# A change to a kernel

A Trainium2 kernel in Tile. Each change is traced through the code before it is run; then its result is given, and at the end why.

## The inputs

From the reference program:

~~~python
kernel_name = 'mk_gnn_preln_d1_gnn_r8_fca230'
_drawn_inputs = setup_inputs
def setup_inputs(seed: int=0):
    np.random.seed(seed)
    _w = jnp.asarray
    def _rec_inputs():
        import jax
        import jax.numpy as jnp
        _gk = jax.random.key(seed)
        x = -0.000202 + 1 * jax.random.normal(jax.random.fold_in(_gk, 1), (6250, 64), jnp.float32)
        _s = jax.random.randint(jax.random.fold_in(_gk, 2), (100000,), 0, 6250, jnp.int32)
        _d = jax.random.randint(jax.random.fold_in(_gk, 3), (100000,), 0, 6250, jnp.int32)
        _loop = jnp.arange(6250, dtype=jnp.int32)
        src = jnp.concatenate([_s, _d, _loop])
        dst = jnp.concatenate([_d, _s, _loop])
        _o = jnp.argsort(dst, stable=True)
        src = src[_o]
        dst = dst[_o]
        edge_attr_64 = -5.16925e-05 + 1.00005 * jax.random.normal(jax.random.fold_in(_gk, 11), (206250, 64), jnp.float32)
        return (x, src, dst, edge_attr_64)
    x, src, dst, edge_attr_64 = _rec_inputs()
    def _L0_gnn_setup():
        import jax, jax.numpy as jnp
        import numpy as np
        N_NODES = 12500
        N_EDGES = 200000
        D = 64
        key = jax.random.key(seed)
        ks = jax.random.split(key, 7)
        x = jax.random.normal(ks[0], (N_NODES, D), dtype=jnp.float32)
        edge_index = jax.random.randint(ks[1], (2, N_EDGES), 0, N_NODES, dtype=jnp.int64)
        edge_attr = jax.random.normal(ks[2], (N_EDGES, D), dtype=jnp.float32)
        s = 1.0 / np.sqrt(D)
        W1 = jax.random.normal(ks[3], (D, D), dtype=jnp.float32) * s
        b1 = jnp.zeros((D,), dtype=jnp.float32)
        W2 = jax.random.normal(ks[4], (D, D), dtype=jnp.float32) * s
        b2 = jnp.zeros((D,), dtype=jnp.float32)
        return {'x': x, 'edge_index': edge_index, 'edge_attr': edge_attr, 'W1': W1, 'b1': b1, 'W2': W2, 'b2': b2}
    _L0_gnn_all = _L0_gnn_setup()
    _L0_gnn_in = {k: v for k, v in _L0_gnn_all.items() if k in ('W1', 'b1', 'W2', 'b2')}
    del _L0_gnn_all
    return {'x': x, 'src': src, 'dst': dst, 'edge_attr_64': edge_attr_64, 'L0_gnn_W1': _L0_gnn_in['W1'], 'L0_gnn_b1': _L0_gnn_in['b1'], 'L0_gnn_W2': _L0_gnn_in['W2'], 'L0_gnn_b2': _L0_gnn_in['b2']}
def setup_inputs(seed=0):
    import zlib
    import numpy as np
    out = dict(_drawn_inputs(seed))
    spreads = {'L0_gnn_b1': (0.0, 0.8), 'L0_gnn_b2': (0.0, 0.8)}
    factors = {}
    for name, (base, spread) in spreads.items():
        noise = np.random.default_rng([zlib.crc32(name.encode()), seed]).standard_normal(out[name].shape)
        drawn = base * np.exp(spread * noise) if base else spread * noise
        out[name] = jnp.asarray(drawn.astype(out[name].dtype))
    for name, factor in factors.items():
        out[name] = (out[name] * factor).astype(out[name].dtype)
    return out
~~~

## The kernel

This version passes the check below.

~~~python
from contextlib import ExitStack
import concourse.bass as bass
import concourse.tile as tile
from concourse import mybir
from concourse.bass import ds
from concourse.masks import make_identity
from concourse._compat import with_exitstack
F32 = mybir.dt.float32
I32 = mybir.dt.int32
I16 = mybir.dt.int16
BF16 = mybir.dt.bfloat16
F16 = mybir.dt.float16
AF = mybir.ActivationFunctionType
ALU = mybir.AluOpType
AX = mybir.AxisListType
DVE = mybir.EngineType.DVE
N, E, D = 6250, 206250, 64
P = 128
G = 6
GE = P * G
NG = E // GE
TE = E - NG * GE
TP, TG = 71, 6
assert TP * TG == TE
TJ = 3
TD = TJ * P - (TE - P)
C = NG * G
CT = TJ + 1
CP = C + G
W = 32
WB = 512
R = 4
NB = N // (P * R)
TN = N - NB * P * R
EPS = 1e-5
LOOK = 12
AHEAD = 9
LAG = 2
AB = 4
RV = 16
H = 3
PP, RR = 128, 49
NP = PP * RR
assert (PP - 1) * RR < N <= NP
LASTR = N - (PP - 1) * RR
PARTS, BB = 24, 2
S = 32
J = P // S
assert PARTS * BB == RR - 1 and PP == P and PARTS % J == 0
Q = PARTS * S // P
XH = 25
CUTS = [0, 13, 25, 37, 49]
assert CUTS[-1] == RR and XH in CUTS
RAW = 3
F0 = 5
SETS = 3
RG = 2 * SETS
HEAD, PERIOD = 2 * RG - 1, 4 * RG - 1
assert (NG + 1 - F0 - HEAD) % PERIOD == 0
WHOLE = [F0 + RG - 1] + list(range(F0 + HEAD + 2 * RG - 1, NG + 1, PERIOD))
UNITS = []
for g in range(F0, NG + 1):
    UNITS.append((g, G - H))
    if g in WHOLE:
        UNITS.append((g, 0))
U = len(UNITS)
KS = U // 2
assert U % (2 * RG) == 0
NCH = KS // SETS
CC = SETS * 2 * H
ROUND = 1.5 * 2 ** 23
BIAS, STEP = 4096, 512
CHECKS = [NG // 4, NG // 2, 3 * NG // 4, NG - 6]
READY = [min(NG, -(-E * P * R * (c + 1) // (N * GE)) + 1) for c in range(NB)]
@with_exitstack
def kernel_body(
    ctx: ExitStack,
    tc: tile.TileContext,
    x: bass.AP,
    src_main: bass.AP,
    src_tail: bass.AP,
    dst_main: bass.AP,
    dst_tail: bass.AP,
    edge_attr: bass.AP,
    w1: bass.AP,
    b1: bass.AP,
    w2: bass.AP,
    b2: bass.AP,
    out: bass.AP,
):
    nc = tc.nc
    ctx.enter_context(tc.manual_schedule())
    const = ctx.enter_context(tc.tile_pool(name="const", bufs=1))
    edge = ctx.enter_context(tc.tile_pool(name="edge", bufs=LOOK))
    work = ctx.enter_context(tc.tile_pool(name="work", bufs=2))
    rank = ctx.enter_context(tc.tile_pool(name="rank", bufs=2))
    dram = ctx.enter_context(tc.tile_pool(name="dram", bufs=1, space=bass.MemoryType.DRAM))
    psum = ctx.enter_context(tc.tile_pool(name="psum", bufs=2, space=bass.MemoryType.PSUM))
    src_sb = const.tile([P, CP], I32, name="src_sb")
    dst_sb = const.tile([P, CP], I32, name="dst_sb")
    FIRST = (F0 + HEAD) * G
    nc.sync.dma_start(out=src_sb[:, :FIRST], in_=src_main[:, :FIRST])
    ln_stack = ExitStack()
    lnp = ln_stack.enter_context(tc.tile_pool(name="ln", bufs=2))
    assert (PP - 1) * RR + XH <= N
    xs = [lnp.tile([PP, n, D], F32, name=f"x{i}", bufs=1) for i, n in enumerate((XH, RR - XH))]
    def x_rows(r, n):
        i = r // XH
        return xs[i][:, r - i * XH:r - i * XH + n]
    eps_sb = const.tile([P, 1], F32, name="eps_sb")
    nc.vector.memset(eps_sb, EPS)
    def x_load(eng, p0, p1, r0, r1, n0):
        i = r0 // XH
        eng.dma_start(out=xs[i][p0:p1, r0 - i * XH:r1 - i * XH].rearrange("p r d -> p (r d)"),
                      in_=bass.AP(tensor=x.tensor, offset=x.offset + n0 * D,
                                  ap=[[RR * D, p1 - p0], [1, (r1 - r0) * D]]))
    low = 112
    x_load(nc.scalar, PP - 1, PP, XH, LASTR, (PP - 1) * RR + XH)
    x_load(nc.scalar, PP - 1, PP, LASTR, RR, 0)
    x_load(nc.sync, 0, PP, 0, XH, 0)
    x_load(nc.sync, 0, low, XH, RR, XH)
    x_load(nc.sync, low, PP - 1, XH, RR, low * RR + XH)
    nc.sync.dma_start(out=dst_sb[:, :C], in_=dst_main)
    nc.sync.dma_start(out=src_sb[:, FIRST:C], in_=src_main[:, FIRST:])
    warm = const.tile([P, 1], F32, name="warm")
    nc.scalar.activation(warm, eps_sb, AF.Sqrt)
    def tail_load(t_sb, tail):
        flat = tail.rearrange("p j -> (p j)")
        nc.sync.dma_start(out=t_sb[:, CP - CT:CP - 1], in_=flat[:TJ * P].rearrange("(p j) -> p j", j=TJ))
        nc.sync.dma_start(out=t_sb[:, CP - 1:], in_=flat[TE - P:].rearrange("(p j) -> p j", j=1))
    nc.vector.memset(src_sb[:, C:CP - CT], 0.0)
    nc.vector.memset(dst_sb[:, C:CP - CT], 0.0)
    w1_sb = const.tile([P, D], F32, name="w1_sb")
    w2_sb = const.tile([D, D], F32, name="w2_sb")
    b1_sb = const.tile([D, 1], F32, name="b1_sb")
    b2_sb = const.tile([P, D], F32, name="b2_sb")
    ident = lnp.tile([P, P], F32, name="ident", bufs=1)
    make_identity(nc, ident)
    slots = const.tile([P, W], F32, name="slots")
    nc.gpsimd.iota(slots, pattern=[[1, W]], base=1, channel_multiplier=0,
                   allow_small_or_imprecise_dtypes=True)
    ones = const.tile([P, P], F32, name="ones")
    nc.vector.memset(ones, 1.0)
    from0 = const.tile([P, S, H], F16, name="from0")
    nc.gpsimd.iota(from0, pattern=[[1, S], [0, H]], base=0, channel_multiplier=0, allow_small_or_imprecise_dtypes=True)
    ident_b = const.tile([P, P], BF16, name="ident_b")
    nc.vector.tensor_copy(ident_b, ident)
    ones_b = const.tile([P, P], F16, name="ones_b")
    nc.vector.memset(ones_b, 1.0)
    upper = const.tile([P, P], F16, name="upper")
    nc.gpsimd.affine_select(out=upper, in_=ones_b, compare_op=ALU.is_gt, fill=0.0, base=0,
                            pattern=[[1, P]], channel_multiplier=-1)
    ids = const.tile([P, Q], F32, name="ids")
    for j in range(J):
        nc.gpsimd.iota(ids[j * S:(j + 1) * S], pattern=[[STEP * J, Q]], base=BIAS + STEP * j,
                       channel_multiplier=1, allow_small_or_imprecise_dtypes=True)
    quarter = const.tile([P, 1], F32, name="quarter")
    for j in range(J):
        nc.vector.memset(quarter[j * S:(j + 1) * S], float(j))
    nodes_of = const.tile([P, BB + 1], F32, name="nodes_of")
    nc.gpsimd.iota(nodes_of, pattern=[[PP, BB + 1]], base=1, channel_multiplier=1, allow_small_or_imprecise_dtypes=True)
    hp = const.tile([PP, RR, 3, D], BF16, name="hp")
    h_rows = dram.tile([NP, D], F32, name="h_rows")
    z = const.tile([P, N + W], F32, name="z")
    zero = const.tile([P, 1], F32, name="zero")
    nc.vector.memset(zero, 0.0)
    nc.scalar.copy(z[D:], zero[D:].to_broadcast([P - D, N + W]))
    nc.vector.memset(z[:D, N:], 0.0)
    eas = [const.tile([P, 2 * G, D], F32, name=f"ea{i}") for i in range(LOOK)]
    def attr_load(ea, g):
        if g < NG:
            nc.sync.dma_start(out=ea.rearrange("p j d -> p (j d)"),
                              in_=edge_attr[g * GE:(g + 1) * GE, :].rearrange("(p j) d -> p (j d)", j=G))
        else:
            nc.sync.dma_start(out=ea[:, G - CT:G - 1].rearrange("p j d -> p (j d)"),
                              in_=edge_attr[C * P:(C + TJ) * P, :].rearrange("(p j) d -> p (j d)", j=TJ))
            nc.sync.dma_start(out=ea[:, G - 1, :], in_=edge_attr[E - P:, :])
    beats = []
    beat = mybir.DependencyInfo(mybir.DependencyClass.Sync, mybir.DependencyReason.ANTI)
    def gather(xg, idx, n, rows, behind=()):
        for j in range(n):
            it = nc.gpsimd.indirect_dma_start(
                out=xg[:, j, :], out_offset=None, in_=rows[:, :],
                in_offset=bass.IndirectOffsetOnAxis(ap=idx[:, j:j + 1], axis=0))
            if j >= n - len(behind):
                tc.add_manual_dep(it.ins, behind[j - n + len(behind)].ins.name, beat, reason="pace")
    def first_col(g):
        return 0 if g < NG else G - CT
    def is_whole(g):
        return g in WHOLE
    def pool_cols(g):
        return G if g < F0 else 0 if is_whole(g) else G - H
    def load(g, behind=()):
        ea = eas[g % LOOK]
        attr_load(ea[:, :G], g)
        lo, hi = first_col(g), pool_cols(g)
        if is_whole(g):
            return ea, None
        if g < F0:
            xg = lnp.tile([P, G, D], F32, name="xr", bufs=F0)
        else:
            xg = edge.tile([P, G - H, D], F32, name="xg")
        gather(xg[:, lo:], src_sb[:, g * G + lo:g * G + hi], hi - lo, x if g < RAW else h_rows, behind)
        return ea, xg
    loaded = [load(g) for g in range(RAW)]
    tail_load(dst_sb, dst_tail)
    tail_load(src_sb, src_tail)
    part = const.tile([P, NCH, CC], F16, name="part")
    node = const.tile([P, NCH, CC], F16, name="node")
    code = const.tile([P, NCH, CC], F32, name="code")
    assert PARTS <= S
    def from0_all(n):
        return from0[:, :n].unsqueeze(1).to_broadcast([P, RG, n, H])
    def over(t, n):
        return t.rearrange("p (g j) -> p g j", j=H).unsqueeze(2).to_broadcast([P, RG, n, H])
    def stretches(t_sb, c0, c1):
        n, g0 = (HEAD, F0) if c0 == 0 else (PERIOD, F0 + HEAD + (c0 - 2) // 4 * PERIOD)
        m = (n + 1) // 2
        t = t_sb[:, g0 * G:(g0 + (c1 - c0) * RG // (n + 1) * n) * G].rearrange("p (e g j) -> p e g j", g=n, j=G)
        return m, ((t[:, :, :m, G - H:], 0, slice(0, m)), (t[:, :, m - 1:m, :H], 1, slice(0, 1)),
                   (t[:, :, m:, G - H:], 1, slice(1, m)))
    def places(c0, c1):
        n = c1 - c0
        row = lnp.tile([P, n, CC], I16, name="row", bufs=1)
        off = lnp.tile([P, n, CC], F32, name="off", bufs=1)
        second = lnp.tile([P, n, CC], I16, name="second", bufs=1)
        third = lnp.tile([P, n, CC], F32, name="third", bufs=1)
        own = lnp.tile([P, n, CC], F32, name="own", bufs=1)
        m, parts = stretches(src_sb, c0, c1)
        for src, w, gs in parts:
            nc.vector.tensor_copy(own.rearrange("p c s -> p (c s)")
                                  .rearrange("p (e w g j) -> p e w g j", w=2, g=m, j=H)[:, :, w, gs], src)
        nc.vector.tensor_scalar(row, own, 1.0 / RR, 0.5 / RR + 0.5, op0=ALU.mult, op1=ALU.add)
        nc.vector.scalar_tensor_tensor(off, row, float(-RR), own, op0=ALU.mult, op1=ALU.add)
        nc.vector.tensor_scalar(second, off, 1.0 / PARTS, (RR + 0.5) / PARTS - 0.5, op0=ALU.mult, op1=ALU.add)
        nc.vector.scalar_tensor_tensor(node[:, c0:c1], second, float(PP), row, op0=ALU.mult, op1=ALU.add)
        nc.vector.tensor_scalar(third, second, float(BB), quarter[:, 0:1], op0=ALU.is_equal, op1=ALU.mult)
        nc.vector.scalar_tensor_tensor(off, second, float(-PARTS), off, op0=ALU.mult, op1=ALU.add)
        nc.vector.scalar_tensor_tensor(part[:, c0:c1], off, float(RR), third, op0=ALU.add, op1=ALU.add)
        nc.vector.tensor_scalar(code[:, c0:c1], part[:, c0:c1], float(STEP), float(BIAS), op0=ALU.mult, op1=ALU.add)
    spot_rows = dram.tile([NCH * CC, P], BF16, name="spot_rows")
    ats, counts, marks, holds, ranks, spot_i = {}, {}, {}, {}, {}, {}
    def rank_at(c):
        ats[c] = rank.tile([P, RG, PARTS, H], F16, name="at")
        nc.vector.tensor_tensor(ats[c], over(part[:, c], PARTS), from0_all(PARTS), ALU.is_equal)
    def rank_count(c):
        ps = psum.tile([P, RG, PARTS, H], F32, name="rows", bufs=1)
        at = ats[c]
        nc.tensor.matmul(ps, upper, at, start=True, stop=False)
        for d in range(1, H):
            last = nc.tensor.matmul(ps[:, :, :, d:], ones_b, at[:, :, :, :H - d], start=False, stop=(d == H - 1))
        if c < 3:
            beats.append(last)
        counts[c] = rank.tile([P, RG, PARTS, H], F16, name="before", bufs=1)
        nc.scalar.copy(counts[c], ps)
    def rank_of(c):
        mine = counts.pop(c)
        nc.vector.tensor_tensor(mine, mine, ats[c], ALU.mult)
        ranks[c] = rank.tile([P, CC], F16, name="rank_of")
        with nc.allow_low_precision("a rank is a whole number below 2048"):
            nc.vector.tensor_reduce(ranks[c].rearrange("p (g j) -> p g j", j=H),
                                    mine.rearrange("p g m j -> p g j m"), AX.X, ALU.add)
        spot_i[c] = rank.tile([P, CC], I16, name="spot_i")
        nc.vector.tensor_tensor(spot_i[c], ranks[c], code[:, c], ALU.add)
    mark_rows = [const.tile([P, RG, S, H], F16, name=f"marks{i}") for i in range(2)]
    for t in mark_rows:
        nc.vector.memset(t, 0.0)
    def rank_marks(c):
        marks[c] = mark_rows[c % 2]
        nc.vector.tensor_tensor(marks[c][:, :, :PARTS], ats.pop(c), over(node[:, c], PARTS), ALU.mult)
    def rank_holds(c):
        holds[c] = rank.tile([P, RG, S, H], F16, name="holds")
        nc.vector.tensor_tensor(holds[c], over(ranks[c], S), from0_all(S), ALU.is_equal)
    def rank_fits(c):
        rk = ranks.pop(c).rearrange("p (g j) -> p g j", j=H)
        split = (0, 1, RG) if UNITS[c * RG][1] == 0 else (0, RG)
        for u, to in zip(split, split[1:]):
            g, c0 = UNITS[c * RG + u]
            mine = slot[:, g * G:(g + to - u) * G].rearrange("p (g j) -> p g j", j=G)[:, :, c0:c0 + H]
            nc.vector.scalar_tensor_tensor(mine, rk[:, u:to], float(S), mine, op0=ALU.is_lt, op1=ALU.mult)
    def rank_turn(c):
        turned = psum.tile([CC, P], BF16, name="rows", bufs=1)
        nc.tensor.transpose(turned, spot_i.pop(c).bitcast(BF16), ident_b)
        sp = rank.tile([CC, P], BF16, name="sp")
        nc.scalar.copy(sp, turned)
        nc.sync.dma_start(out=spot_rows[c * CC:(c + 1) * CC, :], in_=sp)
    lines = {}
    def source(c):
        n = RG // 2
        ps = psum.tile([n * S, 2, n * S], F32, name="rows", bufs=1)
        mk, oh = marks.pop(c), holds.pop(c)
        for u in range(2):
            for t in range(H):
                row = lambda a: a[:, u * n:(u + 1) * n, :, t].rearrange("p g s -> p (g s)")
                last = nc.tensor.matmul(ps[:, u], row(mk), row(oh), start=(t == 0), stop=(t == H - 1))
        if c < 2:
            beats.append(last)
        col = rank.tile([PARTS, RG * S], I16, name="source")
        for i in range(n):
            nc.scalar.copy(col.rearrange("m (u i s) -> m u i s", u=2, s=S)[:, :, i],
                           ps[i * S:i * S + PARTS, :, i * S:(i + 1) * S])
        lines[c] = dram.tile([SETS, PARTS, 2 * S], I16, name="source_row", bufs=3)
        nc.sync.dma_start(out=lines[c].rearrange("k m s -> m k s"), in_=col.rearrange("m (k s) -> m k s", k=SETS))
    half_banks = [psum.tile([P, 512], F32, name=f"half{i}", bufs=1) for i in range(3)]
    halves_made = [0]
    def next_half():
        halves_made[0] += 1
        return half_banks[halves_made[0] % 3]
    def ln_head(r, n):
        xv = x_rows(r, n)
        s = lnp.tile([PP, n], F32, name="ln_s")
        nc.vector.tensor_reduce(s, xv, AX.X, ALU.add)
        nc.vector.tensor_scalar_mul(s, s, 1.0 / D)
        nc.vector.tensor_tensor(xv, xv, s.unsqueeze(2).to_broadcast([PP, n, D]), ALU.subtract)
        sq = lnp.tile([PP, n, D], F32, name="ln_sq")
        nc.scalar.activation(sq, xv, AF.Square)
        return r, n, sq
    def ln_rows(r, n, sq):
        h = x_rows(r, n)
        v = lnp.tile([PP, n], F32, name="ln_v")
        nc.vector.tensor_reduce(v, sq, AX.X, ALU.add)
        nc.scalar.activation(v, v, AF.Sqrt, bias=eps_sb[:PP], scale=1.0 / D)
        nc.vector.reciprocal(v, v)
        nc.vector.scalar_tensor_tensor(h, h, 0.0, v.unsqueeze(2).to_broadcast([PP, n, D]),
                                       op0=ALU.max, op1=ALU.mult)
        nc.sync.dma_start(
            out=h_rows.rearrange("(p r) d -> p r d", r=RR)[:, r:r + n].rearrange("p r d -> p (r d)"),
            in_=h.rearrange("p r d -> p (r d)"),
        )
        return r, n, h
    def ln_turn(r, m, h):
        zv = z[:D, :NP].rearrange("d (p r) -> d p r", r=RR)
        for i in range(0, m, 4):
            n = min(4, m - i)
            pt = next_half()[:D].rearrange("d (u p) -> d u p", u=4)
            for u in range(n):
                nc.tensor.transpose(pt[:, u, :], h[:, i + u, :], ident[:PP, :PP])
            nc.scalar.copy(zv[:, :, r + i:r + i + n], pt[:, :n].rearrange("d u p -> d p u"))
    def ln_parts(r, m, h):
        hv = hp[:, r:r + m]
        rest = lnp.tile([PP, m, D], F32, name="rest")
        nc.scalar.copy(hv[:, :, 0], h)
        yield
        nc.vector.tensor_tensor(rest, h, hv[:, :, 0], ALU.subtract)
        nc.scalar.copy(hv[:, :, 1], rest)
        yield
        nc.vector.tensor_tensor(hv[:, :, 2], rest, hv[:, :, 1], ALU.subtract)
    def combine(xg, ea, n):
        nc.vector.tensor_tensor(xg[:, :n], xg[:, :n], ea[:, :n], ALU.add)
        msg = work.tile([P, G, D], F32, name="msg", bufs=3)
        nc.scalar.activation(msg[:, :n], xg[:, :n], AF.Relu)
        return msg
    left = const.tile([P, CP], I16, name="left")
    flag = const.tile([1, 1], I32, name="flag")
    most = const.tile([P, len(CHECKS)], F32, name="most")
    def find_left(i):
        lo = CHECKS[i - 1] * G if i else 0
        hi = CHECKS[i] * G if i + 1 < len(CHECKS) else CP
        lf, sl = left[:, lo:hi], slot[:, lo:hi]
        nc.vector.tensor_scalar(lf, sl, 1.0, None, op0=ALU.is_lt)
        nc.vector.scalar_tensor_tensor(lf, sl, float(W), lf, op0=ALU.is_gt, op1=ALU.add)
        nc.vector.scalar_tensor_tensor(lf, dst_sb[:, lo:hi], 1.0, lf, op0=ALU.add, op1=ALU.mult)
        if hi == CP:
            nc.vector.memset(left[:TD, CP - 1:], 0.0)
        nc.vector.tensor_reduce(most[:, i:i + 1], lf, AX.X, ALU.max)
        if hi < CP:
            return
        nc.vector.tensor_reduce(most[:, :1], most, AX.X, ALU.max)
        pf = psum.tile([P, R * D], F32, name="rows", bufs=1)
        nc.tensor.matmul(pf[0:1, 0:1], most[:, :1], ones[:, 0:1], start=True, stop=True)
        done = const.tile([1, NG + 1], F32, name="done")
        for c in range(-1, NB):
            to = READY[c + 1] + 1 if c + 1 < NB else NG + 1
            fr = READY[c] + 1 if c >= 0 else 0
            if fr < to:
                nc.vector.memset(done[:, fr:to], float(P * R * (c + 1)))
        nc.vector.tensor_tensor(done, base, done, ALU.is_lt)
        late = const.tile([1, 1], F32, name="late")
        nc.vector.tensor_reduce(late, done, AX.X, ALU.max)
        nc.vector.tensor_tensor(flag, late, pf[0:1, 0:1], ALU.add)
    starts = {}
    def window_start(g):
        if g not in starts:
            assert g % RV == 0
            n = min(RV, NG + 1 - g)
            _, vals = nc.values_load_multi_w_load_instructions(
                dst_sb[0:1, g * G:(g + n - 1) * G + 1:G], engines=(DVE,), min_val=0, max_val=N - 1,
                skip_runtime_bounds_check_because="dst holds numbers of nodes")
            for k, v in enumerate(vals):
                starts[g + k] = v
        return starts[g]
    backs, sources, spots, found, picked, halves, picks = {}, {}, {}, {}, {}, {}, {}
    def source_load(k):
        sources[k] = rank.tile([P, PARTS * 2 * S], I16, name="sources")
        nc.sync.dma_start(out=sources[k][:PP], in_=lines[k // SETS][k % SETS].rearrange("(o m) s -> o (m s)", o=1)
                          .to_broadcast([PP, PARTS * 2 * S]))
    def spot_load(k):
        spots[k] = rank.tile([P, 2 * H * P], BF16, name="spots")
        nc.sync.dma_start(out=spots[k], in_=spot_rows[k * 2 * H:(k + 1) * 2 * H, :]
                          .rearrange("(o t) s -> o (t s)", o=1).to_broadcast([P, 2 * H * P]))
    def find(k, b):
        if b == 0:
            found[k] = hot.tile([P, PARTS * BB + J, 2, S], BF16, name="found")
        n = PARTS if b < BB else J
        nc.vector.tensor_scalar(found[k][:, b * PARTS:b * PARTS + n].rearrange("p m i s -> p (m i s)"),
                                sources[k][:, :n * 2 * S], nodes_of[:, b:b + 1], None, op0=ALU.is_equal)
    far = const.tile([P, 1], F32, name="far")
    nc.vector.tensor_scalar_mul(far, ids[:, Q - 1:], -1.0)
    dists = {}
    def back_far(k):
        dists[k] = rank.tile([P, 2 * H * P], BF16, name="dist", bufs=1)
        nc.scalar.activation(dists[k], spots[k].bitcast(I16), AF.Abs, bias=far)
    def back_near(k):
        nc.scalar.activation(backs[k][:, Q - 1].rearrange("p t s -> p (t s)"), dists.pop(k), AF.Relu,
                             bias=ones[:, 0:1], scale=-1.0)
    def back(k, q0, q1):
        if q0 == 0:
            backs[k] = hot.tile([P, Q, 2 * H, P], BF16, name="backs")
        for q in range(q0, min(q1, Q - 1)):
            nc.vector.tensor_scalar(backs[k][:, q].rearrange("p t s -> p (t s)"), spots[k].bitcast(I16),
                                    ids[:, q:q + 1], None, op0=ALU.is_equal)
        if q1 == Q:
            spots.pop(k)
    def slots_of(k, n0):
        ps = half_banks[n0 // 2 % 3][:, :2 * 3 * D].rearrange("p (u d) -> p u d", u=2)
        for u in range(2):
            i, q = divmod(n0 + u, Q)
            sets = BB + 1 if q == 0 else BB
            for b in range(sets):
                for j in range(J):
                    m = (b * PARTS + q * J) + j if b < BB else BB * PARTS + j
                    last = nc.tensor.matmul(ps[j * S:(j + 1) * S, u], found[k][:, m, i, :],
                                            hp[:, min(m, RR - 1)].rearrange("p t d -> p (t d)"),
                                            start=(b == 0), stop=(b == sets - 1))
        if n0 == 0:
            picked[k] = hot.tile([P, 2 * Q, 3 * D], BF16, name="picked")
        halves[k, n0] = ps
        return last
    def slots_out(k, n0):
        nc.scalar.copy(picked[k][:, n0:n0 + 2], halves.pop((k, n0)))
    def pick(u0, cols):
        k, i = divmod(u0, 2)
        ps = picks[u0]
        for u in cols:
            for q in range(Q):
                last = nc.tensor.matmul(ps[:, u, :3].rearrange("p t d -> p (t d)"), backs[k][:, q, i * H + u, :],
                                        picked[k][:, i * Q + q], start=False, stop=(q == Q - 1), skip_group_check=True)
        return last
    def room(u):
        g, c0 = UNITS[u]
        picks[u] = pick_banks[u % 2]
        parts = taken[g][0][:, H:].rearrange("p (t c) d -> p c t d", c=H)
        if c0:
            nc.scalar.copy(picks[u][:, :H, :3], parts)
        else:
            nc.scalar.copy(picks[u][:, :H, 0], taken[g][0][:, :H])
            nc.scalar.copy(picks[u][:, :H, 1:3], parts[:, :, 1:])
    def group_of(u):
        return UNITS[u][0] if u >= 0 else F0 + u
    def is_last(u):
        return u < 0 or u == U - 1 or UNITS[u + 1][0] != UNITS[u][0]
    def is_first(u):
        return u <= 0 or UNITS[u - 1][0] != UNITS[u][0]
    def span(u):
        g = group_of(u)
        if is_whole(g):
            return UNITS[u][1], UNITS[u][1] + H
        return first_col(g), G
    def norm_edges(xg):
        s = work.tile([P, G], F32, name="raw_s")
        nc.vector.tensor_reduce(s, xg, AX.X, ALU.add)
        nc.vector.tensor_scalar_mul(s, s, 1.0 / D)
        nc.vector.tensor_tensor(xg, xg, s.unsqueeze(2).to_broadcast([P, G, D]), ALU.subtract)
        sq = work.tile([P, G, D], F32, name="msg", bufs=3)
        nc.scalar.activation(sq, xg, AF.Square)
        fill()
        v = work.tile([P, G], F32, name="raw_v")
        nc.vector.tensor_reduce(v, sq, AX.X, ALU.add)
        nc.scalar.activation(v, v, AF.Sqrt, bias=eps_sb, scale=1.0 / D)
        fill()
        nc.vector.reciprocal(v, v)
        nc.vector.scalar_tensor_tensor(xg, xg, 0.0, v.unsqueeze(2).to_broadcast([P, G, D]),
                                       op0=ALU.max, op1=ALU.mult)
    aggs, hots, taken, msgs = {}, {}, {}, {}
    pick_banks = [psum.tile([P, H + 1, 4, D], F32, name=f"pick{i}", bufs=1) for i in range(2)]
    def banks_begin():
        for t in pick_banks:
            flat = t.rearrange("p j t d -> p (j t d)")
            for b in range(0, (H + 1) * 4 * D, 512):
                nc.tensor.matmul(flat[:, b:b + 512], ones_b, mark_rows[0].rearrange("p g s j -> p (g s j)")[:, :512],
                                 start=True, stop=True)
    def tails_begin(i):
        nc.scalar.copy(eas[i][:, G:].rearrange("p j d -> p (j d)"), zero.to_broadcast([P, G * D]))
    def sum_into_z(u):
        at = window_start(group_of(u))
        nc.vector.tensor_tensor(z[:, ds(at, W)], z[:, ds(at, W)], aggs.pop(u), ALU.add)
    def one_hot(u):
        g, (lo, hi) = group_of(u), span(u)
        n = hi - lo
        oh = work.tile([P, G, W], F32, name="oh")
        nc.vector.tensor_tensor(
            oh[:, lo:hi], slot[:, g * G + lo:g * G + hi].unsqueeze(2).to_broadcast([P, n, W]),
            slots.unsqueeze(1).to_broadcast([P, n, W]), ALU.is_equal)
        hots[u] = oh
    def enter(g, behind=()):
        if g <= NG and g not in taken:
            taken[g] = loaded[g] if g < RAW else load(g, behind[first_col(g):])
    def messages(u):
        g, (lo, hi) = group_of(u), span(u)
        ea, xg = taken[g]
        m = pool_cols(g)
        if g < RAW:
            norm_edges(xg)
        if m:
            nc.vector.tensor_tensor(ea[:, lo:m], ea[:, lo:m], xg[:, lo:m], ALU.add)
        if u >= 0:
            c0 = UNITS[u][1]
            nc.vector.tensor_reduce(ea[:, c0:c0 + H], picks.pop(u)[:, :H, :3].rearrange("p j t d -> p j d t"), AX.X, ALU.add)
        msg = work.tile([P, G, D], F32, name="msg", bufs=3)
        nc.scalar.activation(msg[:, lo:hi], ea[:, lo:hi], AF.Relu)
        msgs[u] = msg
        if is_last(u):
            taken.pop(g)
    def window_sum(u):
        (lo, hi), oh, msg = span(u), hots.pop(u), msgs.pop(u)
        pa = half_banks[0][:, 2 * 3 * D + u % AB * W:][:, :W]
        for j in range(lo, hi):
            i = (j - lo) % 2
            last = nc.tensor.matmul(pa[i * D:(i + 1) * D], msg[:, j, :], oh[:, j, :], start=(j < lo + 2), stop=(j >= hi - 2))
        if u < -1:
            beats.append(last)
        aggs[u] = pa
    xbs = {}
    def old_rows(c):
        n0 = c * P * R
        p, r = (P, R) if c < NB else (TN, 1)
        xb = work.tile([P, R, D], F32, name="xb")
        nc.sync.dma_start(out=xb[:p, :r].rearrange("p r d -> p (r d)"),
                          in_=x[n0:n0 + p * r, :].rearrange("(p r) d -> p (r d)", r=r))
        return xb
    def hidden(c):
        n0 = c * P * R
        p, r = (P, R) if c < NB else (TN, 1)
        p1 = psum.tile([D, P * R], F32, name="rows", bufs=1)
        nc.tensor.matmul(p1[:, :p * r], w1_sb, z[:, n0:n0 + p * r], start=True, stop=True)
        xb = xbs.pop(c) if c in xbs else old_rows(c)
        h1 = work.tile([D, R, P], F32, name="h1")
        nc.scalar.activation(h1[:, :r, :p], p1[:, :p * r].rearrange("d (p r) -> d r p", r=r), AF.Relu, bias=b1_sb)
        return h1, xb
    def result(c, h1, xb):
        n0 = c * P * R
        p, r = (P, R) if c < NB else (TN, 1)
        p2 = psum.tile([P, R * D], F32, name="rows", bufs=1)
        for k in range(r):
            nc.tensor.matmul(p2[:p, k * D:(k + 1) * D], h1[:, k, :p], w2_sb, start=True, stop=True)
        o = work.tile([P, R, D], F32, name="o")
        nc.scalar.copy(o[:p, :r].rearrange("p r d -> p (r d)"), p2[:p, :r * D])
        return o, xb
    def store(c, o, xb):
        n0 = c * P * R
        p, r = (P, R) if c < NB else (TN, 1)
        nc.vector.tensor_tensor(xb[:p, :r], xb[:p, :r], b2_sb[:p].unsqueeze(1).to_broadcast([p, r, D]), ALU.add)
        nc.vector.tensor_tensor(o[:p, :r], o[:p, :r], xb[:p, :r], ALU.add)
        nc.sync.dma_start(out=out[n0:n0 + p * r, :].rearrange("(p r) d -> p (r d)", r=r),
                          in_=o[:p, :r].rearrange("p r d -> p (r d)"))
    hid, res = {}, {}
    def blocks_behind(u):
        g = group_of(u)
        for c in sorted(res):
            store(c, *res.pop(c))
        for c in sorted(hid):
            res[c] = result(c, *hid.pop(c))
        for c in range(NB):
            if READY[c] == g and is_last(u):
                hid[c] = hidden(c)
    def chunk(i, then):
        if i % (2 * SETS) == 0 and 0 <= i // (2 * SETS) < NCH:
            then(i // (2 * SETS))
    def is_set(k):
        return 0 <= k < KS
    def half(u):
        g = group_of(u)
        k, i = divmod(u, 2)
        first = ((0, 2), (6, 8))[i]
        later = ((4,), (10,))[i]
        now = is_set(k + 1)
        if is_first(u):
            enter(g + AHEAD, beats[-G + H:])
        if i == 0:
            if is_set(k + 3):
                source_load(k + 3)
        elif is_set(k + 3):
            spot_load(k + 3)
        window_sum(u - 1)
        if u + 1 < U:
            room(u + 1)
        if now:
            for n0 in first:
                begun = slots_of(k + 1, n0)
                slots_out(k + 1, n0)
                if n0 == first[0]:
                    beats.append(begun)
            for n0 in later:
                beats.append(slots_of(k + 1, n0))
        if u + 1 < U:
            beats.append(pick(u + 1, range(H)))
        messages(u)
        if now:
            for n0 in later:
                slots_out(k + 1, n0)
        one_hot(u)
        if i == 0:
            if is_set(k + 1):
                back_near(k + 1)
                back(k + 1, 3, Q)
            sum_into_z(u - LAG)
            blocks_behind(u - LAG)
            if is_set(k + 2):
                find(k + 2, 0)
                find(k + 2, BB)
        else:
            if is_set(k + 2):
                back_far(k + 2)
                find(k + 2, 1)
            sum_into_z(u - LAG)
            blocks_behind(u - LAG)
            if is_set(k + 2):
                back(k + 2, 0, 3)
        chunk(u + 14, rank_at)
        chunk(u + 13, rank_count)
        chunk(u + 12, rank_of)
        chunk(u + 11, rank_marks)
        chunk(u + 11, rank_turn)
        chunk(u + 10, rank_holds)
        chunk(u + 10, rank_fits)
        chunk(u + 9, source)
        if g in CHECKS and is_first(u):
            find_left(CHECKS.index(g))
    def fill():
        while split:
            if next(split[0], True) is None:
                return
            split.pop(0)
    slot = const.tile([P, CP], I16, name="slot")
    base = const.tile([1, NG + 1], F32, name="base")
    def slots_of_edges():
        nc.vector.tensor_copy(dst_sb[0:1, C:C + 1], dst_sb[0:1, CP - CT:CP - CT + 1])
        nc.vector.tensor_copy(base, dst_sb[0:1, 0:C + 1:G])
        pb = psum.tile([P, P * R], F32, name="rows", bufs=1)
        nc.tensor.matmul(pb[:, :NG + 1], ones[0:1, :], base, start=True, stop=True)
        nc.vector.scalar_tensor_tensor(
            slot[:, :C].rearrange("p (g j) -> p g j", j=G),
            dst_sb[:, :C].rearrange("p (g j) -> p g j", j=G), 1.0,
            pb[:, :NG].unsqueeze(2).to_broadcast([P, NG, G]), op0=ALU.add, op1=ALU.subtract)
        nc.vector.scalar_tensor_tensor(
            slot[:, CP - CT:], dst_sb[:, CP - CT:], 1.0,
            pb[:, NG:NG + 1].to_broadcast([P, CT]), op0=ALU.add, op1=ALU.subtract)
        nc.vector.memset(slot[:TD, CP - 1:], 0.0)
        nc.vector.memset(slot[:, C:CP - CT], 1.0)
    heads, rows = [], []
    places(0, 2)
    rank_at(0)
    rank_count(0)
    for r, to in zip(CUTS, CUTS[1:]):
        heads.append(ln_head(r, to - r))
        if r == 0:
            rank_of(0)
            rank_marks(0)
            rank_holds(0)
        if len(heads) > 1:
            rows.append(ln_rows(*heads[-2]))
        if len(rows) > 1:
            ln_turn(*rows[-2])
        if r == CUTS[1]:
            rank_turn(0)
            source(0)
    rows.append(ln_rows(*heads[-1]))
    ln_turn(*rows[-2])
    split = [ln_parts(*r) for r in rows]
    nc.sync.dma_start(out=w1_sb[:D], in_=w1)
    nc.sync.dma_start(out=w1_sb[D:], in_=w1)
    nc.sync.dma_start(out=w2_sb, in_=w2)
    nc.sync.dma_start(out=b1_sb, in_=b1.rearrange("(d o) -> d o", o=1))
    nc.sync.dma_start(out=b2_sb, in_=b2.rearrange("(o d) -> o d", o=1).to_broadcast([P, D]))
    slots_of_edges()
    ln_turn(*rows[-1])
    rank_fits(0)
    for g in range(F0 + 2):
        enter(g)
    places(2, NCH)
    for k in (0, 1):
        source_load(k)
        spot_load(k)
    banks_begin()
    for g in range(F0):
        for i in range(g * LOOK // F0, (g + 1) * LOOK // F0):
            tails_begin(i)
        messages(g - F0)
        one_hot(g - F0)
        if g == 0:
            rank_at(1)
            rank_count(1)
        if g == 1:
            rank_of(1)
            rank_marks(1)
            rank_turn(1)
        if g == 2:
            rank_holds(1)
            rank_fits(1)
            source(1)
        if g == 3:
            rank_at(2)
            rank_count(2)
        if g >= 1:
            window_sum(g - 1 - F0)
        if g > LAG:
            sum_into_z(g - LAG - 1 - F0)
        for e in ((7,), (8,), (9,), (10, 11), (12, 13))[g]:
            enter(e, beats[-2:])
    sum_into_z(-LAG - 1)
    while split:
        fill()
    ln_stack.close()
    hot = ctx.enter_context(tc.tile_pool(name="hot", bufs=2))
    for b in range(BB + 1):
        find(0, b)
    back_far(0)
    back(0, 0, Q)
    back_near(0)
    for n0 in range(0, 2 * Q, 2):
        begun = slots_of(0, n0)
        slots_out(0, n0)
        if n0 % 4 == 0 and n0:
            beats.append(begun)
    source_load(2)
    spot_load(2)
    room(0)
    beats.append(pick(0, range(H)))
    for b in range(BB + 1):
        find(1, b)
    back_far(1)
    back(1, 0, 3)
    for u in range(U):
        half(u)
    xbs[NB] = old_rows(NB)
    for c in sorted(hid):
        res[c] = result(c, *hid.pop(c))
    window_sum(U - 1)
    for c in sorted(res):
        store(c, *res.pop(c))
    for u in range(U - LAG, U):
        sum_into_z(u)
    store(NB, *result(NB, *hidden(NB)))
    def all_windows(msg, lf, n):
        for w in range(0, N, WB):
            wn = min(WB, N - w)
            lw = work.tile([P, G], F32, name="lw")
            nc.vector.tensor_scalar(lw[:, :n], lf, float(w), None, op0=ALU.subtract)
            pw = psum.tile([D, WB], F32, name="rows", bufs=1)
            for j in range(n):
                ow = work.tile([P, WB], F32, name="ow")
                nc.vector.tensor_scalar(ow[:, :wn], wide[:, :wn], lw[:, j:j + 1], None, op0=ALU.is_equal)
                nc.tensor.matmul(pw[:, :wn], msg[:, j, :], ow[:, :wn], start=(j == 0), stop=(j == n - 1))
            nc.vector.tensor_tensor(z[:D, w:w + wn], z[:D, w:w + wn], pw[:, :wn], ALU.add)
    any_left = nc.values_load(flag[0:1, 0:1], min_val=0, max_val=P * N)
    wide = hot.tile([P, PARTS * BB + J, 2, S], BF16, name="found").rearrange("p m i s -> p (m i s)").bitcast(F32)[:, :WB]
    with tc.If(any_left > 0):
        nc.gpsimd.iota(wide, pattern=[[1, WB]], base=1, channel_multiplier=0, allow_small_or_imprecise_dtypes=True)
        with tc.For_i(0, NG, 1) as i:
            idx = work.tile([P, G], I32, name="idx")
            lf = work.tile([P, G], F32, name="lf")
            nc.vector.tensor_copy(idx, src_sb[:, ds(i * G, G)])
            nc.vector.tensor_copy(lf, left[:, ds(i * G, G)])
            ea = eas[0][:, :G]
            nc.sync.dma_start(out=ea.rearrange("p j d -> p (j d)"),
                              in_=edge_attr[ds(i * GE, GE), :].rearrange("(p j) d -> p (j d)", j=G))
            xa = hot.tile([P, G, D], F32, name="xa")
            gather(xa, idx, G, h_rows)
            all_windows(combine(xa, ea, G), lf, G)
        ea = eas[0][:, :G]
        attr_load(ea, NG)
        xa = hot.tile([P, G, D], F32, name="xa")
        gather(xa[:, G - CT:], src_sb[:, CP - CT:], CT, h_rows)
        all_windows(combine(xa[:, G - CT:], ea[:, G - CT:], CT), left[:, CP - CT:], CT)
        for c in range(NB + 1):
            store(c, *result(c, *hidden(c)))
_OUTS = [((N, D), 'float32')]
def kernel(x, src, dst, edge_attr_64, L0_gnn_W1, L0_gnn_b1, L0_gnn_W2, L0_gnn_b2):
    import numpy as _np
    import concourse.bacc as _bacc
    import concourse.tile as _tile
    from concourse import mybir as _mybir
    from concourse.bass_utils import run_bass_kernel_spmd as _run
    def groups(a):
        a = _np.asarray(a)
        main = a[:NG * GE].reshape(NG, P, G).transpose(1, 0, 2).reshape(P, NG * G)
        return main, a[NG * GE:].reshape(TP, TG)
    src_main, src_tail = groups(src)
    dst_main, dst_tail = groups(dst)
    ins = {
        "x": x, "src_main": src_main, "src_tail": src_tail, "dst_main": dst_main, "dst_tail": dst_tail,
        "edge_attr": edge_attr_64, "w1": L0_gnn_W1, "b1": L0_gnn_b1, "w2": L0_gnn_W2, "b2": L0_gnn_b2,
    }
    nc = _bacc.Bacc("TRN2", target_bir_lowering=False, num_devices=1)
    arrays, args = {}, []
    for name, a in ins.items():
        a = _np.ascontiguousarray(a)
        arrays[f"in_{name}_dram"] = a
        args.append(nc.dram_tensor(f"in_{name}_dram", a.shape, _mybir.dt.from_np(a.dtype), kind="ExternalInput").ap())
    for i, (shape, dtype) in enumerate(_OUTS):
        dt = _mybir.dt.from_np(_np.dtype(dtype))
        args.append(nc.dram_tensor(f"out_{i}_dram", shape, dt, kind="ExternalOutput").ap())
    with _tile.TileContext(nc) as tc:
        kernel_body(tc, *args)
    r = _run(nc, [arrays], core_ids=[0])
    got = tuple(r.results[0][f"out_{i}_dram"] for i in range(len(_OUTS)))
    return got[0]
~~~

## The check

Each version is built for the chip and then run in the instruction-level simulator with its race detector on. The run must end, and the outputs must be finite and agree with the reference within bounds. A version can fail by a data race, a semaphore race, a deadlock, NaN or inf, wrong values, a read of memory that it has not written, or a refusal by the build. The simulator fills memory that was never written with NaN and refuses most reads of bytes that still belong to an earlier tile. Tile gives a tile its slot at its first write; tiles of one tag take their slots in the order in which the code first writes them, while other ready work may be reordered; a deadlock over slots is found when the kernel is built.

## Change 1, to the kernel above

~~~diff
--- before.py
+++ after.py
@@ -37,7 +37,7 @@
 AHEAD = 9
 LAG = 2
 AB = 4
-RV = 16
+RV = 2
 H = 3
 PP, RR = 128, 49
 NP = PP * RR
@@ -358,11 +358,15 @@
         hi = CHECKS[i] * G if i + 1 < len(CHECKS) else CP
         lf, sl = left[:, lo:hi], slot[:, lo:hi]
         nc.vector.tensor_scalar(lf, sl, 1.0, None, op0=ALU.is_lt)
+        yield
         nc.vector.scalar_tensor_tensor(lf, sl, float(W), lf, op0=ALU.is_gt, op1=ALU.add)
+        yield
         nc.vector.scalar_tensor_tensor(lf, dst_sb[:, lo:hi], 1.0, lf, op0=ALU.add, op1=ALU.mult)
         if hi == CP:
             nc.vector.memset(left[:TD, CP - 1:], 0.0)
+        yield
         nc.vector.tensor_reduce(most[:, i:i + 1], lf, AX.X, ALU.max)
+        yield
         if hi < CP:
             return
         nc.vector.tensor_reduce(most[:, :1], most, AX.X, ALU.max)
@@ -374,21 +378,21 @@
             fr = READY[c] + 1 if c >= 0 else 0
             if fr < to:
                 nc.vector.memset(done[:, fr:to], float(P * R * (c + 1)))
+        yield
         nc.vector.tensor_tensor(done, base, done, ALU.is_lt)
         late = const.tile([1, 1], F32, name="late")
         nc.vector.tensor_reduce(late, done, AX.X, ALU.max)
         nc.vector.tensor_tensor(flag, late, pf[0:1, 0:1], ALU.add)
     starts = {}
-    def window_start(g):
-        if g not in starts:
-            assert g % RV == 0
+    def starts_for(g):
+        if 0 <= g <= NG and g not in starts:
+            g -= g % RV
             n = min(RV, NG + 1 - g)
             _, vals = nc.values_load_multi_w_load_instructions(
                 dst_sb[0:1, g * G:(g + n - 1) * G + 1:G], engines=(DVE,), min_val=0, max_val=N - 1,
                 skip_runtime_bounds_check_because="dst holds numbers of nodes")
             for k, v in enumerate(vals):
                 starts[g + k] = v
-        return starts[g]
     backs, sources, spots, found, picked, halves, picks = {}, {}, {}, {}, {}, {}, {}
     def source_load(k):
         sources[k] = rank.tile([P, PARTS * 2 * S], I16, name="sources")
@@ -492,7 +496,7 @@
     def tails_begin(i):
         nc.scalar.copy(eas[i][:, G:].rearrange("p j d -> p (j d)"), zero.to_broadcast([P, G * D]))
     def sum_into_z(u):
-        at = window_start(group_of(u))
+        at = starts[group_of(u)]
         nc.vector.tensor_tensor(z[:, ds(at, W)], z[:, ds(at, W)], aggs.pop(u), ALU.add)
     def one_hot(u):
         g, (lo, hi) = group_of(u), span(u)
@@ -566,18 +570,24 @@
     hid, res = {}, {}
     def blocks_behind(u):
         g = group_of(u)
-        for c in sorted(res):
-            store(c, *res.pop(c))
         for c in sorted(hid):
             res[c] = result(c, *hid.pop(c))
         for c in range(NB):
             if READY[c] == g and is_last(u):
                 hid[c] = hidden(c)
+    def blocks_out():
+        for c in sorted(res):
+            if c not in ready:
+                ready.add(c)
+            else:
+                store(c, *res.pop(c))
+    ready = set()
     def chunk(i, then):
         if i % (2 * SETS) == 0 and 0 <= i // (2 * SETS) < NCH:
             then(i // (2 * SETS))
     def is_set(k):
         return 0 <= k < KS
+    searches = []
     def half(u):
         g = group_of(u)
         k, i = divmod(u, 2)
@@ -602,6 +612,7 @@
                     beats.append(begun)
             for n0 in later:
                 beats.append(slots_of(k + 1, n0))
+        blocks_behind(u - LAG - 1)
         if u + 1 < U:
             beats.append(pick(u + 1, range(H)))
         messages(u)
@@ -609,23 +620,25 @@
             for n0 in later:
                 slots_out(k + 1, n0)
         one_hot(u)
+        blocks_out()
         if i == 0:
             if is_set(k + 1):
                 back_near(k + 1)
                 back(k + 1, 3, Q)
             sum_into_z(u - LAG)
-            blocks_behind(u - LAG)
             if is_set(k + 2):
                 find(k + 2, 0)
+                starts_for(group_of(u + 2))
                 find(k + 2, BB)
         else:
             if is_set(k + 2):
                 back_far(k + 2)
                 find(k + 2, 1)
             sum_into_z(u - LAG)
-            blocks_behind(u - LAG)
             if is_set(k + 2):
-                back(k + 2, 0, 3)
+                back(k + 2, 0, 1)
+                starts_for(group_of(u + 2))
+                back(k + 2, 1, 3)
         chunk(u + 14, rank_at)
         chunk(u + 13, rank_count)
         chunk(u + 12, rank_of)
@@ -635,7 +648,9 @@
         chunk(u + 10, rank_fits)
         chunk(u + 9, source)
         if g in CHECKS and is_first(u):
-            find_left(CHECKS.index(g))
+            searches.append(find_left(CHECKS.index(g)))
+        elif searches and next(searches[0], True):
+            searches.pop(0)
     def fill():
         while split:
             if next(split[0], True) is None:
@@ -697,6 +712,7 @@
             tails_begin(i)
         messages(g - F0)
         one_hot(g - F0)
+        starts_for(g)
         if g == 0:
             rank_at(1)
             rank_count(1)
@@ -742,12 +758,15 @@
     back(1, 0, 3)
     for u in range(U):
         half(u)
+    assert not searches
+    blocks_behind(U - LAG - 1)
     xbs[NB] = old_rows(NB)
     for c in sorted(hid):
         res[c] = result(c, *hid.pop(c))
     window_sum(U - 1)
     for c in sorted(res):
         store(c, *res.pop(c))
+    starts_for(NG)
     for u in range(U - LAG, U):
         sum_into_z(u)
     store(NB, *result(NB, *hidden(NB)))
~~~

### Trace

1. The diff, hunk by hunk.
- `RV = 2`: DVE register loads now take two window starts at a time, not sixteen.
- `find_left` becomes a generator with yields. It touches `left`, `most`, `done`, `flag` and `pf` (PSUM, tag `rows`, `bufs=1`).
- `window_start` becomes `starts_for(g)`, which only loads; `sum_into_z` reads `starts[...]`.
- `blocks_behind` loses its stores; `blocks_out` stores one half later, through the set `ready`.
- In `half`, `blocks_behind(u - LAG - 1)` moves ahead of `pick`, `messages` and `sum_into_z`. `blocks_out()` follows `one_hot`, and `starts_for(group_of(u + 2))` is added in both branches. Searches are stepped at the end.
- The prologue gains `starts_for(g)`. The epilogue gains `assert not searches`, `blocks_behind(U - LAG - 1)` and `starts_for(NG)`.

2. Constants. NG = 268, C = 1608, CP = 1614, NB = 12. `WHOLE` is 10, then 27, 50, ..., 257, twelve groups. U = 264 + 12 = 276 and KS = 138. No whole group follows 257, so units 269..275 are groups 262..268. `READY[c]` is 22(c+1)+1: 23, 45, ..., 243, and `READY[11]` = 265.

3. Is every window start loaded before its use? The prologue loads pairs (0,1), (2,3), (4,5). `half(0)` loads group_of(2) = 7, hence 6 and 7; `half(1)` loads 8 and 9. `half(2)` sums unit 0 (group 5) and `half(3)` sums unit 1 (group 6): both present. A middle trip, u = 100, loads the start of unit 102, summed at u = 104. The last load under `is_set(k + 2)` is k = 135, u = 271, unit 273, group 266, giving 266 and 267. `starts_for(NG)` reads `dst_sb[0:1, 1608:1609:6]`, one element, which `slots_of_edges` wrote into column C. The line `starts_for(NG)` before the final `sum_into_z` loop closes this.

4. Is `hidden(c)` still behind the sums it needs? At `half(u)`, `blocks_behind(u - 3)` follows `sum_into_z(u - 3)`, issued in `half(u - 1)`. For c = 0, group 23's sum precedes the read of z. That is in order.

5. Are the stores complete and single? `result` puts c into `res`; `blocks_out` in the same half adds c to `ready`, and in the next half stores and pops it. For c = 11, `hidden(11)` runs when group_of(u - 3) = 265, so u - 3 = 272 and u = 275, the last half. The epilogue `blocks_behind(273)` makes its result and the `res` loop stores it. Two `xb` slots hold blocks 11 and 12. Closed.

6. Do the searches end in time? `next` gives None at a yield and True at exhaustion, so `elif searches and next(searches[0], True)` pops rightly. The first three searches take five steps each and have dozens of halves. The last is appended at u = 269 (group 262). Steps 1 to 4 run at u = 270..273. Step 5 at u = 274 writes `pf` by matmul, fills `done` and yields. Step 6 at u = 275 writes `flag` and exhausts, so `assert not searches` holds with nothing spare.

7. Does anything else take tag `rows` between step 5 and step 6? `pf` is written at the end of `half(274)` and last read by `nc.vector.tensor_tensor(flag, late, pf[0:1, 0:1], ALU.add)` at the end of `half(275)`. By step 5, `half(275)` runs `hidden(11)`, whose `p1 = psum.tile([D, P * R], F32, name="rows", bufs=1)` is written by `nc.tensor.matmul(p1[:, :p * r], w1_sb, z[:, n0:n0 + p * r], ...)`. With one slot, that matmul cannot start until `pf` is released, which needs the `flag` instruction.

8. Could the wait simply resolve, PE idling while DVE runs on to `flag`? In code order after `hidden(11)`, DVE has the adds and reduce of `messages(275)`, `one_hot(275)`, `sum_into_z(273)`, then the search's last three instructions.
- `messages(275)` on DVE reads picks made by `room(275)` and `pick(275)` in `half(274)`: free.
- `one_hot(275)` reuses the `oh` slot of unit 273, read by `window_sum(273)` in `half(274)`: free.
- `blocks_out()` finds `res` empty.
- `sum_into_z(273)` reads `aggs` from `window_sum(273)`, done in `half(274)`, but also writes `z[:, ds(at, W)]` at a register offset.

9. Does that write wait on `p1`? `hidden(11)` reads `z[:, 5632:6144]` earlier in code order. The write starts at a run-time value, declared only as 0 to N - 1, so it may overlap those columns and the write-after-read dependency must be kept. `sum_into_z(273)` therefore waits for the `p1` matmul.

10. The chain closes. The `p1` matmul waits for the slot of `pf`; that slot waits for `flag`; `flag` stands behind `sum_into_z(273)` in DVE's order, fixed by `tc.manual_schedule()`; and `sum_into_z(273)` waits for the `p1` matmul. The Trainium skill's PSUM page states that the VectorE queue is strict FIFO, so once placed in that order `flag` cannot overtake. Only a builder that moved the search's tail ahead of the sum would break the cycle, and the manual schedule speaks against that.

11. Do earlier searches meet the same thing? For i = 0, 1, 2, `if hi < CP: return` stops before `pf`, so no bank is held across a yield. Before the change the matmul and `flag` were in one call, with no `rows` tile between them.

12. Remaining places. The `left` and `slot` parts that the last search reads are not changed meanwhile: the last `rank_fits` is chunk 45 at u = 260, before that search begins. `done` and `most` are written before their reads. The result and hidden tiles of other blocks fall in different halves, 22 groups apart, and each `rows` tile there is consumed before the next. No further fault shows.

13. Weighing. Window starts, stores and search counts close. The fault is `pf` held over a yield while `hidden(11)` needs the same single PSUM slot, tied into a cycle by the order of z accesses. It does not depend on timing. The forecast is a deadlock, most likely reported over slots at build.

Verdict before the run: it deadlocks (chance of passing: 13 in 100).

### Result

The version deadlocked.

~~~text
DeadlockException: Deadlock detected!
Tile rows_32237 (needed by I-32238, InstMatmult from kernel.py::549) is waiting for a slot of tag 'rows' (without tag= or offset=, a tile's tag is its name) of pool 'psum' (bufs=1); all of that tag's slots are held by rows_32215.
If the tiles on a line above must be live at the same time, raise bufs= for their tag or give some of them another tag.
  line 832, in kernel: with _tile.TileContext(nc) as tc:
~~~

## Trying a fix

Steps 7 to 10 found this: `rows_32215`, which holds the only slot, is `pf`, and I-32238 at line 549 is `hidden(11)`'s `p1` matmul. A repair must allocate, fill and read `pf` without a yield between; moving its matmul behind the yield keeps every search step.

~~~diff
--- before.py
+++ after.py
@@ -371,6 +371,4 @@
             return
         nc.vector.tensor_reduce(most[:, :1], most, AX.X, ALU.max)
-        pf = psum.tile([P, R * D], F32, name="rows", bufs=1)
-        nc.tensor.matmul(pf[0:1, 0:1], most[:, :1], ones[:, 0:1], start=True, stop=True)
         done = const.tile([1, NG + 1], F32, name="done")
         for c in range(-1, NB):
@@ -380,4 +378,6 @@
                 nc.vector.memset(done[:, fr:to], float(P * R * (c + 1)))
         yield
+        pf = psum.tile([P, R * D], F32, name="rows", bufs=1)
+        nc.tensor.matmul(pf[0:1, 0:1], most[:, :1], ones[:, 0:1], start=True, stop=True)
         nc.vector.tensor_tensor(done, base, done, ALU.is_lt)
         late = const.tile([1, 1], F32, name="late")
~~~

In `half(275)` the `p1` matmul and its activation now come before `pf` takes the slot, and `flag` frees it before `result(11)` needs it. `sum_into_z(273)` waits only for `p1`. The search keeps six steps, so `assert not searches` still holds, and no tile is added. The remaining risk is a fault hidden behind the deadlock, perhaps in the window-start loads or the later stores, though both traced cleanly. A pass is likely. Chance of passing: 87 in 100.

The patched version passed the check.

The pass confirms that the deadlock goes once `pf` is filled and read within one search step; it does not test each link of step 10, nor was the patched version run on a chip. The patch cures the fault and gives up only issuing that matmul one half earlier. "must" in the cause's "must allocate, fill and read `pf` without a yield between" is too strong: a yield is harmless where no other `rows` tile is requested in the gap. The words that `sum_into_z(273)` "waits only for `p1`" leave out `window_sum(273)`, whose result it reads; that sum is issued in `half(274)` and does not wait for `pf`.

## Why change 1 failed

A tile keeps its slot until its last access, which is Tile's release rule; with one slot, another tile of the tag has to wait for that access. The wait becomes a deadlock when the access itself stands behind work that needs the waiting instruction, as it did here through `z`. In the unchanged kernel `find_left` ran through in one call, so no other `rows` tile could be asked for before `flag` had read `pf`.

On a chip. The build stops while the instructions are being ordered, so no program exists and nothing reaches a chip.

The trace in hindsight. Steps 7 to 10 decided it, and they hold.

Step 9's dependency through the run-time offset, and step 10's fixed order under `tc.manual_schedule()`, rested on builder behaviour not printed in the code. The result shows the deadlock, though not each link. Step 6's tight end stays in the patched version: the yields number the same, and the assertion `assert not searches` still holds there. The run showed no second fault.

To carry over. When a function is split by yields, look for a tile that is held over a yield, from its first write to its last access. If code run in the gap asks for the same tag while all of the tag's slots are held, check that the last access does not stand behind work that needs the waiting instruction.
